# A change to a kernel

A Trainium2 kernel in raw Bass. Each change is traced through the code before it is run; then its result is given, and at the end why.

## The inputs

From the reference program:

~~~python
kernel_name = 'mk_early_fusion_d2_tok_img768_r4_2fbfd4'
~~~

The reference program's inputs, by name, type and shape:

~~~text
x: float32 [16, 3, 96, 96]
txt: float32 [16, 77, 192]
L0_tok_conv_w: float32 [192, 3, 16, 16]
L0_tok_conv_b: float32 [192]
L0_tok_pos_table: float32 [1024, 192]
L0_attn_memory: float32 [8, 192]
L0_attn_Wq: float32 [192, 192]
L0_attn_bq: float32 [192]
L0_attn_Wk: float32 [192, 192]
L0_attn_bk: float32 [192]
L0_attn_Wv: float32 [192, 192]
L0_attn_bv: float32 [192]
L0_attn_Wo: float32 [192, 192]
L0_attn_bo: float32 [192]
L0_ffn_scale: float32 [192]
L0_ffn_gate_w: float32 [16, 192]
L0_ffn_gate_b: float32 [16]
L0_ffn_w1: float32 [16, 192, 384]
L0_ffn_b1: float32 [16, 384]
L0_ffn_w2: float32 [16, 192, 192]
L0_ffn_b2: float32 [16, 192]
L1_attn_w_qkv: float32 [576, 192]
L1_attn_w_g0: float32 [288, 96]
L1_attn_w_g1: float32 [288, 96]
L1_attn_w_proj: float32 [192, 192]
L1_attn_b_proj: float32 [192]
L1_ffn_wq: float32 [192, 192]
L1_ffn_bq: float32 [192]
L1_ffn_wk: float32 [192, 192]
L1_ffn_bk: float32 [192]
L1_ffn_wv: float32 [192, 192]
L1_ffn_bv: float32 [192]
L1_ffn_wo: float32 [192, 192]
L1_ffn_bo: float32 [192]
L1_ffn_ln1_g: float32 [192]
L1_ffn_ln1_b: float32 [192]
L1_ffn_ln2_g: float32 [192]
L1_ffn_ln2_b: float32 [192]
L1_ffn_fc1_w: float32 [768, 192]
L1_ffn_fc1_b: float32 [768]
L1_ffn_fc2_w: float32 [192, 768]
L1_ffn_fc2_b: float32 [192]
L1_ffn_r_ln_g: float32 [192]
L1_ffn_r_ln_b: float32 [192]
L1_ffn_r_in_w: float32 [128, 192]
L1_ffn_r_in_b: float32 [128]
L1_ffn_r_o1_w: float32 [128, 256]
L1_ffn_r_o1_b: float32 [128]
L1_ffn_r_o2_w: float32 [64, 128]
L1_ffn_r_o2_b: float32 [64]
L1_ffn_r_o3_w: float32 [4, 64]
L1_ffn_r_o3_b: float32 [4]
L1_ffn_lra_down: float32 [3, 64, 192]
L1_ffn_lra_up: float32 [3, 192, 64]
~~~

## The kernel

This version passes the check below. Parts that the changes do not touch are left out, as marked.

~~~python
from contextlib import ExitStack
import numpy as np
import concourse.bass as bass
from concourse import mybir
ALU = mybir.AluOpType
ACT = mybir.ActivationFunctionType
AX = mybir.AxisListType
F32 = mybir.dt.float32
F32R = mybir.dt.float32r
U32 = mybir.dt.uint32
I32 = mybir.dt.int32
B = 16
# ... lines 13 to 24 left out
E, TOPK, I = 16, 4, 192
# ... lines 26 to 30 left out
        self.sem, self.per = sem, per
# ... lines 32 to 45 left out
def done(s, it, n):
    return s.sem, s.per * (it + 1) + n + 1
def before(n, ring, per):
    return n - ring if n >= ring else max(m for m in range(per) if m % ring == n % ring) - per
def credit(eng, *sems):
    for s in sems:
        eng.sem_inc(s.sem, s.per)
def settle(eng, S):
    eng.sem_inc(S.settled, 1)
# ... lines 55 to 80 left out
class X:
    rows = 128
    halves = 2
    steps = STEPS // halves
    tokens = B // halves * N
    cap = tokens + rows
    blocks = (tokens * TOPK + E * (rows - 1)) // rows
    wide = 3 * I
    spare = blocks - -(-tokens * TOPK // rows)
    dump = E * cap
# ... lines 91 to 101 stand in the diff
    nx, t0, at = X.blocks, TABLE * h, slice(X.blocks * h, X.blocks * (h + 1))
    if part == 0:
        nv.tensor_tensor(S.tat[:, h, :], T.full[0:1, h, :], S.bands[0:1, h, :], ALU.add).then_inc(S.tails_ok, 1)
        nv.tensor_tensor(T.over, bc(T.full[:, h, :].unsqueeze(2), [N, E, E]), bc(S.steps[0:N, :].unsqueeze(1), [N, E, E]), ALU.is_gt
                         ).then_inc(S.table, 1)
        dve.wait_ge(S.table, t0 + 2)
        nv.tensor_reduce(T.nb[:], T.over, AX.X, ALU.add).then_inc(S.table, 1)
        dve.wait_ge(S.table, t0 + 3)
        nv.tensor_tensor(T.below, S.upto[0:N, :, :], bc(T.nb[:].unsqueeze(1), [N, E, E]), ALU.mult).then_inc(S.table, 1)
        dve.wait_ge(S.table, t0 + 4)
        nv.tensor_reduce(T.cum[:], T.below, AX.X, ALU.add).then_inc(S.table, 1)
    if part == 1:
        dve.wait_ge(S.table, t0 + 5)
        nv.tensor_tensor(T.le[:], bc(T.cum[0:1, :].unsqueeze(1), [1, nx, E]), bc(S.iota[0:1, 0:nx].unsqueeze(2), [1, nx, E]), ALU.is_le
                         ).then_inc(S.table, 1)
        dve.wait_ge(S.table, t0 + 6)
        nv.tensor_reduce(T.eb[:], T.le[:], AX.X, ALU.add).then_inc(S.table, 1)
        dve.wait_ge(S.table, t0 + 7)
        nv.tensor_tensor(T.le[:], T.le[:], bc(T.cum[0:1, :].unsqueeze(1), [1, nx, E]), ALU.mult).then_inc(S.table, 1)
    if part == 2:
        dve.wait_ge(S.table, t0 + 8)
        nv.tensor_reduce(T.start[:], T.le[:], AX.X, ALU.max).then_inc(S.table, 1)
        nv.tensor_scalar(T.ew[:], T.eb[:], float(E - 1), float(X.wide), ALU.min, ALU.mult).then_inc(S.table, 1)
        nv.tensor_tensor(T.first[:], T.cum[:], T.nb[:], ALU.subtract).then_inc(S.table, 1)
        dve.wait_ge(S.table, t0 + 11)
        nv.scalar_tensor_tensor(out=S.shift[:, h, :], in0=T.first[:], scalar=float(X.rows), in1=S.bands[0:N, h, :], op0=ALU.mult,
                                op1=ALU.subtract).then_inc(S.shift_ok, 1)
        nv.tensor_tensor(T.inner[:], S.iota[0:1, 0:nx], T.start[:], ALU.subtract).then_inc(S.table, 1)
        nv.tensor_copy(S.wat[:, at], T.ew[:]).then_inc(S.table_ok, 1)
        dve.wait_ge(S.table, t0 + 12)
        nv.tensor_scalar(T.inner[:], T.inner[:], float(X.rows), None, ALU.mult).then_inc(S.table, 1)
        dve.wait_ge(S.table, t0 + 13)
        nv.scalar_tensor_tensor(out=T.row[:], in0=T.eb[:], scalar=float(X.cap), in1=T.inner[:], op0=ALU.mult, op1=ALU.add
                                ).then_inc(S.table, 1)
        dve.wait_ge(S.table, t0 + 14)
        nv.tensor_scalar(S.rat[:, at], T.row[:], float(h * X.half), None, ALU.add).then_inc(S.table_ok, 1)
def scattered(nc, dram, S, it, c0, c1):
    for c in range(c0, c1):
        j, k = it * G + c // TOPK, c % TOPK
        nc.gpsimd.indirect_dma_start(
            out=dram.xs, out_offset=bass.IndirectOffsetOnAxis(ap=S.pos[:, j, k:k + 1], axis=0),
            in_=S.t[:, j, :], in_offset=None).then_inc(S.sent[it], 16)
def collected(nc, pool, dram, S, it, c0, c1):
    if it >= 2:
        pool.wait_ge(S.mixed, G * TOPK * (it - 1))
    for c in range(c0, c1):
        j, k = c // TOPK, c % TOPK
        nc.gpsimd.indirect_dma_start(
            out=S.yk[:, it % 2, j, k, :], out_offset=None, in_=dram.ys[it // X.steps],
            in_offset=bass.IndirectOffsetOnAxis(ap=S.place[:, it * G + j, k:k + 1], axis=0)).then_inc(S.got[it], 16)
# ... lines 152 to 179 left out
def attn0_phase(nc, dram, S):
    with ExitStack() as ctx:
        def sb(name, shape, dt=F32):
            return ctx.enter_context(nc.sbuf_tensor("a0_" + name, shape, dt))
        def sem(name, per):
            return counted(nc, ctx, "a0_" + name, per)
# ... lines 186 to 190 left out
        S.w1h, S.w1l = sb("w1h", [LO, 3 * D], F32R), sb("w1l", [LO, 3 * D], F32R)
        S.w2hh, S.w2l = sb("w2hh", [2 * HI, 3 * D], F32R), sb("w2l", [HI, 3 * D], F32R)
# ... lines 193 to 202 left out
        e4, s4, r4, w4 = sb("e4", [N, G, TOPK]), sb("s4", [N, G]), sb("r4", [N, G]), sb("w4", [N, G, TOPK])
# ... lines 204 to 208 left out
        SC, PT, O1, O2, H0, H1 = range(6)
        att = Tiles(nc, ctx, "a0_att", bank[3:6], ["dve", "act", "act", "dve", "dve", "dve"])
        T1, T2, LG, RK = range(4)
        rout = Tiles(nc, ctx, "a0_rout", bank[6:8], ["act", "dve", "dve", "dve"])
        mean1_ok, mean2_ok = sem("mean1_ok", 2 * G), sem("mean2_ok", 2 * G)
        rstd1_ok, root2_ok = sem("rstd1_ok", 2), sem("root2_ok", 6)
        xn_ok, xh_ok, t_ok, ta_ok, hx_ok = sem("xn_ok", G), sem("xh_ok", 2), sem("t_ok", 2), sem("ta_ok", 2), sem("hx_ok", G)
        whole_ok, rest_ok = (ctx.enter_context(nc.semaphore("a0_" + n)) for n in ("whole_ok", "rest_ok"))
        mx_ok, exp_ok, sum_ok, rec_ok, p_ok = (sem(n, 1) for n in ("mx_ok", "exp_ok", "sum_ok", "rec_ok", "p_ok"))
        TOP, E4, IDX, IDXF, OH, MASK, CARRY, S4, R4, SHARE, OHS, POSF, POS, PICKS = 0, 4, 5, 9, 10, 11, 12, 16, 17, 18, 19, 20, 21, 22
        picked, e4x_ok = sem("picked", PICKS), sem("e4x_ok", 1)
        KT = CHANNELS * PATCH * PATCH // 128
        ODD = 64
        n_patches, n_conv = STEPS * KT * G * NP, KT * D
        patches = S.wa[:, 0:n_patches].rearrange("p (s k n) -> p s k n", s=STEPS, k=KT)
        conv = S.wa[:, n_patches:n_patches + n_conv].rearrange("p (k n) -> p k n", k=KT)
        pos = S.wa[0:ODD + NP, n_patches + n_conv:n_patches + n_conv + D]
        convb = S.wa[0:ODD + NP, n_patches + n_conv + D:n_patches + n_conv + 2 * D]
        one = lambda name: ctx.enter_context(nc.semaphore("a0_" + name))
        patches_in, txt_in = [one(f"patches_in{i}") for i in range(STEPS)], [one(f"txt_in{i}") for i in range(STEPS)]
        pos_in, pos_ok, tok_ps, tok_ok, ident0, later_in = (one(n) for n in ("pos_in", "pos_ok", "tok_ps", "tok_ok", "ident0", "later_in"))
        block = ctx.enter_context(nc.Block())
        def rows(it):
            return S.H[0:N, :, :].rearrange("p b d -> p (b d)")[:, bass.ds(it * (G * D), G * D)].rearrange(
# ... lines 233 to 237 left out
        def steps(eng, lead, body, tail):
# ... lines 239 to 241 left out
            tail(STEPS - 1)
        @block.tensor
        def _(pe):
# ... lines 245 to 267 left out
            def qk(it):
                pe.wait_ge(*proj.copied(it, X1))
                pe.wait_ge(*proj.copied(it, X2))
                for n, col in ((Q1, w.q), (K1, w.k)):
                    for half, (c0, c1) in enumerate(((0, LO), (LO, D))):
                        pe.wait_ge(*proj.free(it, n + half))
                        o = images(proj.bank(n + half)[0:c1 - c0, 0:G * NK])
# ... lines 275 to 301 left out
            def p_transposed(it):
                pe.wait_ge(*done(p_ok, it, 0))
                pe.wait_ge(*att.free(it, PT))
                for j in range(G):
                    m = nc.tensor.transpose(att.bank(PT)[0:NK, j * N:(j + 1) * N], p[:, j, :], S.ident[0:N, 0:N])
                m.then_inc(att.filled.sem, 1)
# ... lines 308 to 326 left out
            def logits(it):
                pe.wait_ge(*rout.copied(it, T1))
                pe.wait_ge(*rout.copied(it, T2))
                pe.wait_ge(*rout.free(it, LG))
                for j in range(G):
                    o = rout.bank(LG)[0:N, j * E:(j + 1) * E]
                    mm(o, tS1[:, j, :], S.w0a[:, w.g:w.g + E], start=True, stop=False)
                    m = mm(o, tS2[0:HI + 1, j, :], S.w0b[:, w.g:w.g + E], start=False, stop=True)
                m.then_inc(rout.filled.sem, 1)
            def ranks(it):
                pe.wait_ge(*done(picked, it, MASK))
                pe.wait_ge(*done(picked, it, CARRY + G - 1))
                pe.wait_ge(*rout.free(it, RK))
                o = rout.bank(RK)[0:N, 0:G * E]
                mm(o, S.ahead[0:N, 0:N], mask[:].rearrange("p g e -> p (g e)"), start=True, stop=False)
                mm(o, S.ones[0:N, 0:N], carry[:].rearrange("p g e -> p (g e)"), start=False, stop=True
                   ).then_inc(rout.filled.sem, 1)
# ... lines 344 to 359 left out
            def t_transposed(it):
                if it == X.steps:
                    pe.wait_ge(S.table, 1)
                pe.wait_ge(*rout.free(it, T2))
                pe.wait_ge(*rout.free(it, T1))
                for m, c0, c1 in ((T1, 0, LO), (T2, LO, D)):
                    for j in range(G):
                        if m == T1:
                            pe.wait_ge(*done((t_ok, ta_ok)[j // 2], it, j % 2))
                        i = nc.tensor.transpose(rout.bank(m)[0:c1 - c0, j * N:(j + 1) * N], t[:, it * G + j, c0:c1], S.ident[0:N, 0:N])
                    i.then_inc(rout.filled.sem, 1)
# ... lines 371 to 387 stand in the diff
                    counts(it // X.steps - 1)
            def tail(it):
                t_transposed(it)
                logits(it)
                ranks(it)
                counts(X.halves - 1)
            steps(pe, lead, body, tail)
        @block.scalar
        def _(act):
            credit(act, *(ts.outs["act"] for ts in (proj, att, rout)), exp_ok, xh_ok, ta_ok, hx_ok, e4x_ok)
# ... lines 398 to 413 left out
            def x_high(it):
                act.wait_ge(*done(proj.filled, it, X1))
                cp(c1h[:, :, 0:N], images(proj.bank(X1)[0:LO, 0:GN]), ACT.Copy).then_inc(xh_ok.sem, 1)
                act.wait_ge(*done(proj.filled, it, X2))
                cp(c2s[0:HI, :, 0:N], images(proj.bank(X2)[0:HI, 0:GN]), ACT.Copy).then_inc(xh_ok.sem, 1)
            def rows_out(it):
                act.wait_ge(*done(root2_ok, it, 5))
                for j in (2, 3):
                    cp(t[:, it * G + j, :], S.H[0:N, it * G + j, :], ACT.Identity, scale=rs2[:, 1, j:j + 1], bias=nm[:, 1, j:j + 1]
                       ).then_inc(ta_ok.sem, 1)
# ... lines 424 to 436 left out
            def v_copy(it):
                act.wait_ge(*done(proj.filled, it, V1))
                act.wait_ge(*done(att.filled, it, O2 - att.filled.per))
                cp(v[:, 2:4, :], proj.bank(V1)[0:NK, 0:2 * D].rearrange("p (g n) -> p g n", g=2), ACT.Copy
                   ).then_inc(proj.out(V1), 1)
            def exp(it):
                act.wait_ge(*att.copied(it, SC))
                cp(p[:], p[:], ACT.Exp, scale=float(D) ** -0.5).then_inc(exp_ok.sem, 1)
            def p_copy(it):
                act.wait_ge(*done(att.filled, it, PT))
                cp(pT[:], images(att.bank(PT)[0:NK, 0:GN]), ACT.Copy).then_inc(att.out(PT), 1)
# ... lines 448 to 450 left out
            def t_copy(it):
                act.wait_ge(*done(rout.filled, it, T1))
                act.wait_ge(*done(rout.filled, it, LG - rout.filled.per))
                cp(tS1[:], images(rout.bank(T1)[0:LO, 0:GN]), ACT.Identity, scale=S.c0a[:, w.cs:w.cs + 1]
                   ).then_inc(rout.out(T1), 1)
            def top_exp(it):
                act.wait_ge(*done(picked, it, E4))
                cp(e4[:], e4[:], ACT.Exp).then_inc(e4x_ok.sem, 1)
            def shifted():
                act.wait_ge(S.experts_in, 16 * 9)
                lin = S.wb[HI:HI + 1, :].rearrange("p (e f) -> p e f", e=E)[:, :, I:2 * I]
                cp(lin, lin, ACT.Copy, bias=1.0).then_inc(S.shifted, 1)
            def lead():
                loads()
                whole()
# ... lines 466 to 482 stand in the diff
                    keep(it - 1)
                o_copy(it)
                if not first:
                    top_exp(it - 1)
                if it == 2:
                    shifted()
            def tail(it):
                rows_out(it)
                t_copy(it)
# ... lines 492 to 494 left out
            steps(act, lead, body, tail)
        @block.gpsimd
        def _(pool):
            credit(pool, rstd1_ok, root2_ok)
            ts, tt = nc.gpsimd.tensor_scalar, nc.gpsimd.tensor_tensor
            def constants():
# ... lines 501 to 508 left out
                for h in range(X.halves):
                    ts(S.bands[:, h, :], S.iota[:, 0:E], float(X.cap), float(h * X.half), ALU.mult, ALU.add).then_inc(S.consts_ok, 1)
                ts(S.steps[:], S.iota[:, 0:E], float(X.rows), None, ALU.mult).then_inc(S.consts_ok, 1)
# ... lines 512 to 530 left out
            def root2(it):
                pool.wait_ge(*done(mean2_ok, it, 2 * G - 1))
                pool.wait_ge(*done(hx_ok, it, -1))
                ts(ve2[:, 0, :], mv2[:, :, 1], 1.0, EPS, ALU.mult, ALU.add).then_inc(root2_ok.sem, 1)
                ts(ve2[:, 1, :], mv2[:, :, 1], 1.0 + EPS, EPS * EPS, ALU.mult, ALU.add).then_inc(root2_ok.sem, 1)
                pool.wait_ge(*done(root2_ok, it, 1))
                tt(rs2[:], ve2[:], S.mhalf[0:N, :].rearrange("p (r g) -> p r g", r=2), ALU.pow).then_inc(root2_ok.sem, 1)
                pool.wait_ge(*done(root2_ok, it, 2))
                tt(mc[:], bc(mv2[:, :, 0].unsqueeze(1), [N, 2, G]), rs2[:], ALU.mult).then_inc(root2_ok.sem, 1)
                ts(up1[:], rs2[:, 0, :], 1.0, None, ALU.add).then_inc(root2_ok.sem, 1)
                pool.wait_ge(*done(root2_ok, it, 3))
                ts(nm[:], mc[:], -1.0, None, ALU.mult).then_inc(root2_ok.sem, 1)
            def scatter(it, c0, c1):
                pool.wait_ge(*done(picked, it, POS))
                scattered(nc, dram, S, it, c0, c1)
# ... lines 546 to 562 stand in the diff
            credit(dve, mean1_ok, mean2_ok, xn_ok, t_ok, *(ts.outs["dve"] for ts in (proj, att, rout)),
                   mx_ok, sum_ok, rec_ok, p_ok, picked)
            nv = nc.vector
            def mean(it, st, m, m_ok):
                src = rows(it)
                for j in range(G):
                    nv.bn_stats(st[:, j, :], src[:, j, :]).then_inc(m_ok.sem, 1)
                dve.wait_ge(*done(m_ok, it, G - 1))
                for j in range(G):
                    nv.bn_aggr(m[:, j, :], st[:, j, :]).then_inc(m_ok.sem, 1)
            def norm(it, m, m_ok, r, r_ok, out, ok):
                src = rows(it)
# ... lines 575 to 590 left out
            def mean1(it):
                dve.wait_ge(tok_ok, 2 * (it + 1))
                dve.wait_ge(txt_in[it], 16)
                mean(it, stats, mv, mean1_ok)
            def norm1(it):
                dve.wait_ge(*done(proj.filled, it, X2 - proj.filled.per))
                norm(it, mv, mean1_ok, rstd, rstd1_ok, xn, xn_ok)
# ... lines 598 to 621 left out
            def v_copy(it):
                dve.wait_ge(*done(att.filled, it, O2 - att.filled.per))
                dve.wait_ge(*done(proj.filled, it, V0))
                nv.tensor_copy(v[:, 0:2, :], proj.bank(V0)[0:NK, 0:2 * D].rearrange("p (g n) -> p g n", g=2)
                               ).then_inc(proj.out(V0), 1)
            def softmax_in(it):
                sc = images(att.bank(SC)[0:N, 0:G * NK])
                dve.wait_ge(*done(att.filled, it, SC))
                nv.tensor_reduce(mx[:], sc, AX.X, ALU.max).then_inc(mx_ok.sem, 1)
                dve.wait_ge(*done(mx_ok, it, 0))
                dve.wait_ge(*done(att.filled, it, PT - att.filled.per))
                nv.tensor_tensor(p[:], sc, bc(mx[:].unsqueeze(2), [N, G, NK]), ALU.subtract).then_inc(att.out(SC), 1)
            def softmax_out(it):
                dve.wait_ge(*done(exp_ok, it, 0))
                nv.tensor_reduce(rs[:], p[:], AX.X, ALU.add).then_inc(sum_ok.sem, 1)
                dve.wait_ge(*done(sum_ok, it, 0))
                nv.reciprocal(ri[:], rs[:]).then_inc(rec_ok.sem, 1)
                dve.wait_ge(*done(rec_ok, it, 0))
                nv.tensor_tensor(p[:], p[:], bc(ri[:].unsqueeze(2), [N, G, NK]), ALU.mult).then_inc(p_ok.sem, 1)
# ... lines 641 to 644 left out
            def residual(it):
                hg = rows(it)
# ... lines 647 to 654 left out
            def rows_out(it):
                dve.wait_ge(*done(mean2_ok, it, 2 * G - 1))
                dve.wait_ge(*done(root2_ok, it, 2))
                for j in (0, 1):
                    nv.tensor_scalar(t[:, it * G + j, :], S.H[0:N, it * G + j, :], mv2[:, j, 0:1], rs2[:, 1, j:j + 1],
                                     ALU.subtract, ALU.mult).then_inc(t_ok.sem, 1)
            def t_copy(it):
                dve.wait_ge(*done(rout.filled, it, T2))
                dve.wait_ge(*done(rout.filled, it, LG - rout.filled.per))
                nv.tensor_scalar(tS2[0:HI, :, :], images(rout.bank(T2)[0:HI, 0:GN]), S.c0b[:, w.cs:w.cs + 1], None, ALU.mult
                                 ).then_inc(rout.out(T2), 1)
            def top4(it):
                dve.wait_ge(*done(rout.filled, it, LG))
                nv.tensor_copy(g[:], images(rout.bank(LG)[0:N, 0:G * E])).then_inc(rout.out(LG), 1)
                dve.wait_ge(*rout.copied(it, LG))
                for j in range(G):
                    nv.max(top[:, j, :], g[:, j, :]).then_inc(picked.sem, 1)
                dve.wait_ge(*done(picked, it, TOP + G - 1))
                nv.tensor_tensor(e4[:], top[:, :, 0:TOPK], bc(top[:, :, 0:1], [N, G, TOPK]), ALU.subtract
                                 ).then_inc(picked.sem, 1)
                for j in range(G):
                    nv.max_index(idx[:, j, :], top[:, j, :], g[:, j, :]).then_inc(picked.sem, 1)
                dve.wait_ge(*done(picked, it, IDX + G - 1))
                nv.tensor_copy(idxf[:], idx[:, :, 0:TOPK]).then_inc(picked.sem, 1)
            def chosen(it):
                dve.wait_ge(*done(picked, it, IDXF))
                nv.tensor_tensor(oh(it), bc(S.iota[0:N, 0:E].unsqueeze(1).unsqueeze(3), [N, G, E, TOPK]),
                                 bc(idxf[:].unsqueeze(2), [N, G, E, TOPK]), ALU.is_equal).then_inc(picked.sem, 1)
                dve.wait_ge(*done(picked, it, OH))
                dve.wait_ge(*done(rout.filled, it, RK - rout.filled.per))
                nv.tensor_reduce(mask[:], oh(it), AX.X, ALU.add).then_inc(picked.sem, 1)
                if it % X.steps:
                    nv.tensor_copy(carry[:, 0, :], count[:]).then_inc(picked.sem, 1)
                else:
                    nv.memset(carry[:, 0, :], 0.0).then_inc(picked.sem, 1)
                dve.wait_ge(*done(picked, it, MASK))
                for j in range(1, G):
                    dve.wait_ge(*done(picked, it, CARRY + j - 1))
                    nv.tensor_tensor(carry[:, j, :], carry[:, j - 1, :], mask[:, j - 1, :], ALU.add).then_inc(picked.sem, 1)
                dve.wait_ge(*done(picked, it, CARRY + G - 1))
                i = nv.tensor_tensor(count[:], carry[:, G - 1, :], mask[:, G - 1, :], ALU.add)
                if it % X.steps == X.steps - 1:
                    i.then_inc(S.count_ok, 1)
            def weights(it):
                dve.wait_ge(*done(e4x_ok, it, 0))
                nv.tensor_reduce(s4[:], e4[:], AX.X, ALU.add).then_inc(picked.sem, 1)
                dve.wait_ge(*done(picked, it, S4))
                nv.reciprocal(r4[:], s4[:]).then_inc(picked.sem, 1)
                dve.wait_ge(*done(picked, it, R4))
                nv.tensor_tensor(S.w4[:, it * G:(it + 1) * G, :], e4[:], bc(r4[:].unsqueeze(2), [N, G, TOPK]), ALU.mult
                                 ).then_inc(picked.sem, 1)
            def positions(it):
                dve.wait_ge(*done(rout.filled, it, RK))
                nv.tensor_tensor(slot[:], images(rout.bank(RK)[0:N, 0:G * E]), bc(S.bands[0:N, it // X.steps, :].unsqueeze(1), [N, G, E]), ALU.add
                                 ).then_inc(rout.out(RK), 1)
                dve.wait_ge(*rout.copied(it, RK))
                nv.tensor_tensor(ohs[:], oh(it), bc(slot[:].unsqueeze(3), [N, G, E, TOPK]), ALU.mult).then_inc(picked.sem, 1)
                dve.wait_ge(*done(picked, it, OHS))
                nv.tensor_reduce(S.posf[:, it * G:(it + 1) * G, :], ohs[:].rearrange("p g e k -> p g k e"), AX.X, ALU.add).then_inc(picked.sem, 1)
                dve.wait_ge(*done(picked, it, POSF))
                nv.tensor_copy(S.pos[:, it * G:(it + 1) * G, :], S.posf[:, it * G:(it + 1) * G, :]).then_inc(picked.sem, 1)
# ... lines 716 to 719 left out
            def lead():
                positioned()
                embedded(0)
                mean1(0)
                embedded(1)
                rest()
                norm1(0)
                embedded(2)
                x_low(0)
                embedded(3)
# ... lines 730 to 758 stand in the diff
                    full(it // X.steps - 1)
                if last:
                    for part in range(3):
                        block_table(nc, dve, S, 0, part)
            def tail(it):
                mean2(it)
                rows_out(it)
                t_copy(it)
                top4(it)
                chosen(it)
                weights(it)
                positions(it)
                full(X.halves - 1)
                dve.wait_ge(*done(picked, STEPS - 1, POS))
            steps(dve, lead, body, tail)
        @block.sync
        def _(sp):
            sp.dma_start(conv, dram.conv).then_inc(patches_in[0], 16)
            for i in range(STEPS):
                sp.dma_start(patches[:, i, :, :], dram.patches[:, i, :, :]).then_inc(patches_in[i], 16)
                sp.dma_start(S.H[NP:N, i * G:(i + 1) * G, :], dram.txt[i * G:(i + 1) * G, :, :].rearrange("b t d -> t b d")
                             ).then_inc(txt_in[i], 16)
            for c in (3, 2, 1, 0):
                e = slice(c * 4 * X.wide, (c + 1) * 4 * X.wide)
                if c == 2:
                    sp.wait_ge(tok_ps, STEPS)
                    sp.wait_ge(tok_ok, 2 * STEPS)
                sp.dma_start(S.wa[:, e], dram.wa[:, e]).then_inc(S.experts_in, 16)
                sp.dma_start(S.wb[0:HI, e], dram.wb[0:HI, e]).then_inc(S.experts_in, 16)
            sp.dma_start(S.wb[HI:HI + 1, :], dram.wb[HI:HI + 1, :]).then_inc(S.experts_in, 16)
            sp.wait_ge(S.consts_ok, S.n_consts)
            for h in range(X.halves):
                for i in range(X.spare):
                    r0 = h * X.half + X.dump + i * X.rows
                    sp.dma_start(dram.xs[r0:r0 + X.rows, :], S.zeros[:]).then_inc(S.zeroed, 16)
            tails(sp, dram, S, 0, 0, E)
def experts_phase(nc, dram, S):
    LIMIT, ALPHA = 7.0, 1.702
    SIG_LIMIT = float(1.0 / (1.0 + np.exp(-ALPHA * LIMIT)))
    R, NB = X.rows, X.halves * X.blocks
# ... lines 799 to 801 left out
    with ExitStack() as ctx:
        def sb(name, shape, dt=F32):
            return ctx.enter_context(nc.sbuf_tensor("ex_" + name, shape, dt))
        def sem(name):
            return ctx.enter_context(nc.semaphore("ex_" + name))
# ... lines 807 to 811 left out
        up = [ctx.enter_context(nc.psum_tensor(f"ex_up{i}", [128, 2, 512], F32)) for i in range(2)]
# ... lines 813 to 822 left out
        def _(sp):
            def load(b):
                row = sp.value_load(S.rat[0:1, b:b + 1], min_val=0, max_val=X.last)
                if b >= RING:
                    sp.wait_ge(xt_ps, (b - RING) // 2 + 1)
                sp.dma_start(xb[:, b % RING, :], dram.xs[bass.ds(row, R), :]).then_inc(x_in[b % RING], 16)
            def store(b):
                sp.wait_ge(y_ok, b // 2 + 1)
                sp.dma_start(dram.ys[b // HB][b % HB * R:(b % HB + 1) * R, :], yb[:, b % RING, :]).then_inc(y_out[b % RING], 16)
            def ready(h):
                sp.wait_ge(S.table_ok, 2 * (h + 1))
                sp.wait_ge(S.zeroed, 16 * (X.halves * X.spare + E * (h + 1)))
                for it in range(X.steps * h, X.steps * (h + 1)):
                    sp.wait_ge(S.sent[it], 16 * G * TOPK)
            ready(0)
# ... lines 838 to 845 stand in the diff
                    load(b + RING)
                if b % 2 and b >= 5:
                    store(b - 5)
                    store(b - 4)
            for b in range(NB - 4, NB):
                store(b)
            for s in range(RING):
                sp.wait_ge(y_out[s], 16 * -(-(NB - s) // RING))
        @block.tensor
        def _(pe):
# ... lines 856 to 869 left out
            def widened(p):
                for h in range(2):
                    b = 2 * p + h
                    at_weight[b] = pe.value_load(S.wat[0:1, b:b + 1], min_val=0, max_val=(E - 1) * X.wide)
# ... lines 874 to 879 left out
                for h in range(2):
                    w, t = at_weight[2 * p + h], slice(h * R, (h + 1) * R)
                    o = up[p % 2][:, h, 0:2 * I]
                    mm(o, x1[:, p % 3, t], S.wa[:, bass.ds(w, 2 * I)], start=True, stop=False)
                    m = mm(o, x2[:, p % 3, t], S.wb[:, bass.ds(w, 2 * I)], start=False, stop=True)
# ... lines 885 to 895 left out
            def narrowed(p):
# ... lines 897 to 900 left out
                for h in range(2):
                    w, t = at_weight.pop(2 * p + h) + 2 * I, slice(h * R, (h + 1) * R)
                    o = yp[:, h * D:(h + 1) * D]
                    mm(o, a1[:, p % 2, t], S.wa[:, bass.ds(w, D)], start=True, stop=False)
                    m = mm(o, a2[:, p % 2, t], S.wb[:, bass.ds(w, D)], start=False, stop=True)
# ... lines 906 to 922 left out
        def _(act):
# ... lines 924 to 942 left out
                cp(yb[:, s:s + 2, :], yp[:, 0:2 * D].rearrange("p (h d) -> p h d", h=2), ACT.Copy).then_inc(y_ok, 1)
            x_copy(0)
            x_copy(1)
            sigmoid(0)
            for p in range(NPAIR):
                if p + 1 < NPAIR:
# ... lines 949 to 954 stand in the diff
        @block.vector
        def _(dve):
            nv = nc.vector
            def gated(p):
                dve.wait_ge(up_ps, p + 1)
                dve.wait_ge(sg_ok, p + 1)
# ... lines 961 to 981 left out
            def places(h):
                dve.wait_ge(S.shift_ok, h + 1)
                js = slice(h * BH, (h + 1) * BH)
                nv.tensor_tensor(ohy, S.oh[:, js, :, :], bc(S.shift[:, h, :].unsqueeze(1).unsqueeze(3), [N, BH, E, TOPK]), ALU.mult
                                 ).then_inc(place, 1)
                dve.wait_ge(place, 3 * h + 1)
                nv.tensor_reduce(moved[:], ohy.rearrange("p g e k -> p g k e"), AX.X, ALU.add).then_inc(place, 1)
                dve.wait_ge(place, 3 * h + 2)
# ... lines 990 to 1002 stand in the diff
                    mixed(nc, dve, S, 0, p - (NPAIR - 7))
        @block.gpsimd
        def _(pool):
            for it in range(X.steps, STEPS):
                scattered(nc, dram, S, it, 0, G * TOPK)
# ... lines 1008 to 1012 left out
def attn1_phase(nc, dram, S):
# ... lines 1014 to 1017 left out
    NU = len(UNITS)
# ... lines 1019 to 1022 left out
    with ExitStack() as ctx:
        def sb(name, shape, dt=F32):
            return ctx.enter_context(nc.sbuf_tensor("a1_" + name, shape, dt))
        def sem(name, per):
            return counted(nc, ctx, "a1_" + name, per)
# ... lines 1028 to 1047 left out
        mx_ok, exp_ok = sem("mx_ok", NU), sem("exp_ok", NU)
        sum_ok, rec_ok, nrm_ok = sem("sum_ok", 2), sem("rec_ok", 2), sem("nrm_ok", 2)
# ... lines 1050 to 1054 left out
        def rows(it):
            return S.H[0:N, :, :].rearrange("p b d -> p (b d)")[:, bass.ds(it * (G * D), G * D)].rearrange(
                "p (b d) -> p b d", b=G)
        def steps(eng, lead, body, tail):
# ... lines 1059 to 1061 left out
            tail(STEPS - 1)
# ... lines 1063 to 1065 left out
        def _(sp):
            for t, src in S.late_loads:
                sp.dma_start(t, src).then_inc(S.late_in, 16)
            sp.wait_ge(S.late_in, 16 * len(S.late_loads))
        @block.tensor
        def _(pe):
# ... lines 1072 to 1245 left out
            def tail(it):
                late_o(it)
                late_h(it)
            steps(pe, lead, body, tail)
        @block.scalar
        def _(act):
# ... lines 1252 to 1260 left out
            def exp(it, n):
                act.wait_ge(*units.copied(it, n))
                pp = p[:, n % SLOTS, :, :]
                cp(pp, pp, ACT.Exp, scale=SCALE).then_inc(exp_ok.sem, 1)
# ... lines 1265 to 1268 left out
            def lead():
# ... lines 1270 to 1273 left out
                for n in range(AHEAD):
                    exp(0, n)
                evac(0, proj, Q1, q[:, 1, :], 128)
                pre_v(0)
            def body(it, first, last):
                for n in range(NU):
                    act.wait_ge(*done(pt_ps, it, n))
                    cp(pT[:, n % 3, :, :], PT[0:N, 0:GN], ACT.Copy).then_inc(pt_out.sem, 1)
                    if n + AHEAD < NU or not last:
                        exp(*unit(it, n + AHEAD))
# ... lines 1284 to 1328 left out
        def _(dve):
            credit(dve, mean_ok, xn_ok, proj.outs["dve"], group.outs["dve"], units.outs["dve"], mx_ok, sum_ok, rec_ok,
# ... lines 1331 to 1335 left out
            def stat(it):
                hg = rows(it)
# ... lines 1338 to 1342 left out
            def norm(it):
                hg = rows(it)
# ... lines 1345 to 1358 left out
            def softmax_in(it, n):
                sc = images(units.bank(n)[0:N, 0:GN])
                dve.wait_ge(*done(units.filled, it, n))
                nv.tensor_reduce(mx[:, n % 2, :], sc, AX.X, ALU.max).then_inc(mx_ok.sem, 1)
                dve.wait_ge(*done(mx_ok, it, n))
# ... lines 1364 to 1366 left out
            def normalise(it, i):
# ... lines 1368 to 1370 left out
                nv.tensor_reduce(rs[:], pp, AX.X, ALU.add).then_inc(sum_ok.sem, 1)
                dve.wait_ge(*done(sum_ok, it, i))
                nv.reciprocal(ri[:], rs[:]).then_inc(rec_ok.sem, 1)
                dve.wait_ge(*done(rec_ok, it, i))
# ... lines 1375 to 1380 left out
            def divide(it, g):
                tile = O[0:N, :].rearrange("p (g h d) -> p g h d", g=G, h=HQ)
                dve.wait_ge(*done(back_ps, it, g))
                nv.reciprocal(den[:], tile[:, :, :, HD]).then_inc(den_ok.sem, 1)
# ... lines 1385 to 1394 left out
            def late_h(it):
                for h in range(2):
                    dve.wait_ge(*done(group.filled, it, HH0 + h))
                    hh = rows(it)[:, 2 * h:2 * h + 2, :]
# ... lines 1399 to 1458 left out
            def tail(it):
                late_o(it)
                late_h(it)
            steps(dve, lead, body, tail)
def ffn1_phase(nc, dram, S):
    HEADS, HD, MLP, RHD = 12, D // 12, 768, 128
    NU, KF = HEADS, MLP // 128
# ... lines 1466 to 1468 left out
    with ExitStack() as ctx:
        def sb(name, shape, dt=F32):
            return ctx.enter_context(nc.sbuf_tensor("f_" + name, shape, dt))
        def sem(name, per):
            return counted(nc, ctx, "f_" + name, per)
# ... lines 1474 to 1501 left out
        mx_ok, exp_ok = sem("mx_ok", NU), sem("exp_ok", NU)
# ... lines 1503 to 1509 left out
        def rows(it):
            return S.H[0:N, :, :].rearrange("p b d -> p (b d)")[:, bass.ds(it * (G * D), G * D)].rearrange(
                "p (b d) -> p b d", b=G)
        def steps(eng, lead, body, tail):
            lead()
            body(0, True, False)
            with eng.Fori(1, STEPS - 1) as it:
                body(it, False, False)
            body(STEPS - 1, False, True)
            tail(STEPS - 1)
# ... lines 1520 to 1522 left out
        def _(sp):
            credit(sp, stored)
            def store(it):
                sp.wait_ge(*late.copied(it, UP + 1))
                settle(sp, S)
                sp.dma_start(dram.out[bass.ds(it * G, G), :, :].rearrange("b t d -> t b d"), rows(it)).then_inc(stored.sem, 16)
# ... lines 1529 to 1531 left out
            steps(sp, lambda: None, body, store)
            sp.wait_ge(*done(stored, STEPS - 1, 15))
        @block.tensor
        def _(pe):
            credit(pe, proj.filled, late.filled, units.filled, pt_ps, pv_ps, back_ps)
            mm = nc.tensor.matmul
            def linear(o, lo, hi, xs):
                mm(o, lo, xs[0], start=True, stop=False)
                return mm(o, hi, xs[1], start=False, stop=True)
# ... lines 1541 to 1752 left out
            def tail(it):
# ... lines 1754 to 1764 left out
            steps(pe, lead, body, tail)
        @block.scalar
        def _(act):
# ... lines 1768 to 1797 left out
            def exp(it, n):
                act.wait_ge(*units.copied(it, n))
                pp = p[:, n % (AHEAD + 1), :, :]
                cp(pp, pp, ACT.Exp, scale=float(HD) ** -0.5).then_inc(exp_ok.sem, 1)
# ... lines 1802 to 1811 left out
            def lead():
# ... lines 1813 to 1819 left out
                for n in range(AHEAD):
                    exp(0, n)
            def body(it, first, last):
                for n in range(NU):
# ... lines 1824 to 1827 left out
                    if n + AHEAD < NU or not last:
                        exp(*unit(it, n + AHEAD))
# ... lines 1830 to 1857 left out
            def tail(it):
# ... lines 1859 to 1864 left out
            steps(act, lead, body, tail)
        @block.gpsimd
        def _(pool):
# ... lines 1868 to 1884 left out
            def out(it):
                pool.wait_ge(*done(out_ok, it, G - 1))
                hg = rows(it)
# ... lines 1888 to 1903 left out
            def tail(it):
                power(it, 2)
                out(it)
            steps(pool, lead, body, tail)
        @block.vector
        def _(dve):
            credit(dve, *mean_ok, x_ok, z_ok, y_ok, proj.outs["dve"], late.outs["dve"], units.outs["dve"],
                   gm_ok, gs_ok, bit_ok, nb_ok, sel_ok, mx_ok, den_ok, o_ok, hh_ok, out_ok)
# ... lines 1912 to 1930 left out
            def pre_x(it):
                dve.wait_ge(*done(xmid_ok, it, -1))
                norm(it, 0, rows(it), xnext, x_ok)
# ... lines 1934 to 1945 left out
            def pre_mean(it):
                dve.wait_ge(*proj.copied(it, R))
                nv.tensor_reduce(gm[:], e[:, :, 1:N], AX.X, ALU.add).then_inc(gm_ok.sem, 1)
# ... lines 1949 to 1958 left out
            def softmax_in(it, n):
                sc = images(units.bank(n)[0:N, 0:GN])
                dve.wait_ge(*done(units.filled, it, n))
                nv.tensor_reduce(mx[:, n % 2, :], sc, AX.X, ALU.max).then_inc(mx_ok.sem, 1)
                dve.wait_ge(*done(mx_ok, it, n))
# ... lines 1964 to 1980 left out
            def divide(it, g):
                tile = O[0:N, :].rearrange("p (g h d) -> p g h d", g=G, h=HQ)
                dve.wait_ge(*done(back_ps, it, g))
                nv.reciprocal(den[:], tile[:, :, :, HD]).then_inc(den_ok.sem, 1)
# ... lines 1985 to 2033 left out
            def late_up(it):
                dve.wait_ge(*done(hx_ok, it, 0))
                for h in range(2):
                    dve.wait_ge(*done(late.filled, it, UP + h))
                    hj = rows(it)[:, 2 * h:2 * h + 2, :]
# ... lines 2039 to 2049 left out
            def body(it, first, last):
                for n in range(NU):
# ... lines 2052 to 2057 left out
                    if n == 0 and not last:
                        stat(it + 1, 0, rows(it + 1))
# ... lines 2060 to 2101 left out
            def tail(it):
# ... lines 2103 to 2113 left out
            steps(dve, lead, body, tail)
def program(nc, dram):
    with ExitStack() as ctx:
        def sb(name, shape, dt=F32):
            return ctx.enter_context(nc.sbuf_tensor(name, shape, dt))
        S = Names()
        S.H = sb("H", [128, B, D])
        S.ident, S.iota, S.mhalf = sb("ident", [128, 128]), sb("iota", [128, X.blocks]), sb("mhalf", [128, 8])
        S.bands = sb("bands", [128, X.halves, E])
        S.steps, S.upto = sb("bsteps", [128, E]), sb("upto", [128, E, E])
        S.ahead, S.ones = sb("ahead", [N, N]), sb("ones", [N, N])
        S.consts_ok = ctx.enter_context(nc.semaphore("consts_ok"))
        S.settled = ctx.enter_context(nc.semaphore("settled"))
        S.weights_in = ctx.enter_context(nc.semaphore("weights_in"))
        o0 = dram.w0a.shape[1]
        S.w0a, S.w0b = sb("w0a", [LO, o0]), sb("w0b", [HI + 1, o0])
        S.c0a, S.c0b = sb("c0a", [LO, 4]), sb("c0b", [HI, 4])
        S.mem1, S.mem2 = sb("mem1", [LO, M]), sb("mem2", [HI, M])
        S.a0_o2, S.a0_tS2 = sb("a0_o2", [HI + 1, G, N]), sb("a0_tS2", [HI + 33, G, N])
        S.place, S.w4 = sb("place", [N, B, TOPK], U32), sb("shares", [N, B, TOPK])
        S.count_ok, S.shift_ok, S.place_ok, S.tails_ok, S.table_ok, S.zeroed, S.experts_in, S.mixed, S.shifted, S.count_ps, S.table = (ctx.enter_context(nc.semaphore(n)) for n in (
            "count_ok", "shift_ok", "place_ok", "tails_ok", "table_ok", "zeroed", "experts_in", "mixed", "shifted", "count_ps", "table"))
        S.sent, S.got = ([ctx.enter_context(nc.semaphore(f"{n}{i}")) for i in range(STEPS)] for n in ("sent", "got"))
        S.w1w, S.w1g = sb("w1w", [D // 2 + 1, 2, 512 + 2 * D]), sb("w1g", [D // 2, 2, 3 * D // 2])
        S.a1_v, S.a1_out1 = sb("a1_v", [N, G, 8, 32]), sb("a1_out1", [D // 2 + 1, GN])
        S.work = sb("work", [128, 2 * G * TOPK * D])
        S.yk = S.work[0:N, :].rearrange("p (r g k d) -> p r g k d", r=2, g=G, k=TOPK)
        with ExitStack() as early:
            def eb(name, shape, dt=F32):
                return early.enter_context(nc.sbuf_tensor("e_" + name, shape, dt))
# ... lines 2144 to 2146 left out
            S.ex_x2, S.ex_a2 = eb("ex_x2", [HI + 1, 3, 2 * X.rows]), eb("ex_a2", [HI + 1, 2, 2 * X.rows])
            S.tat, S.zeros = eb("tat", [1, X.halves, E], I32), eb("zeros", [X.rows, D])
            S.t = eb("t", [N, B, D])
            T = S.tb = Names()
# ... lines 2151 to 2158 left out
            S.fills += [(S.ones[:], 1.0), (S.zeros[:], 0.0), (S.ex_x2[HI:HI + 1, :, :], 1.0), (S.ex_a2[HI:HI + 1, :, :], 1.0)]
# ... lines 2160 to 2166 left out
        S.w4a, S.w4b = sb("w4a", [LO, W4.width]), sb("w4b", [2 * HI, W4.width])
        S.c4a, S.c4b = sb("c4a", [LO, 22]), sb("c4b", [HI, 7])
        S.ro1, S.ro2, S.ro3 = sb("ro1", [128, 2, 128]), sb("ro2", [128, 64]), sb("ro3", [65, 4])
        S.fc2, S.fc2b, S.ones1 = sb("fc2", [128, 6, D]), sb("fc2b", [1, D]), sb("ones1", [1, N])
        S.f_xa2, S.f_o2, S.f_h2 = sb("f_xa2", [2 * HI, GN]), sb("f_o2", [HI + 1, GN]), sb("f_h2", [65, GN])
        S.f_v = sb("f_v", [N, G, 12, 32])
        S.late_fill = [(S.f_v[:], 0.0), (S.f_o2[HI:HI + 1, :], 1.0), (S.f_h2[64:65, :], 1.0),
                       (S.f_v[:, :, :, D // 12:D // 12 + 1], 1.0), (S.ones1[:], 1.0)]
        S.late_loads = [(t[:], d) for t, d in ((S.w4a, dram.w4a), (S.w4b, dram.w4b), (S.c4a, dram.c4a), (S.c4b, dram.c4b),
                                               (S.ro1, dram.ro1), (S.ro2, dram.ro2), (S.ro3, dram.ro3), (S.fc2, dram.fc2),
                                               (S.fc2b, dram.fc2b))]
        S.late_fill_ok = ctx.enter_context(nc.semaphore("late_fill_ok"))
        S.early_ok = ctx.enter_context(nc.semaphore("early_ok"))
        S.e_stats, S.e_mv, S.e_veps, S.e_rstd = sb("e_stats", [N, G, 6]), sb("e_mv", [N, G, 2]), sb("e_veps", [N, G]), sb("e_rstd", [N, G])
        S.e_x, S.e_z = sb("e_x", [N, G, D]), sb("e_z", [N, G, D])
        S.late_in = ctx.enter_context(nc.semaphore("late_in"))
        attn1_phase(nc, dram, S)
        ffn1_phase(nc, dram, S)
def kernel(**inputs):
# ... lines 2186 to 2189 left out
    arrays, dram = {}, Names()
    def give(name, x):
        x = np.ascontiguousarray(x)
        arrays["in_" + name] = x
        return nc.dram_tensor("in_" + name, x.shape, mybir.dt.from_np(x.dtype), kind="ExternalInput").ap()
    patches = a["x"].reshape(B, CHANNELS, GRID, PATCH, GRID, PATCH).transpose(1, 3, 5, 0, 2, 4).reshape(-1, 128, B * NP)
    dram.patches = give("patches", patches.reshape(-1, 128, STEPS, G * NP).transpose(1, 2, 0, 3))
    dram.conv = give("conv", a["L0_tok_conv_w"].reshape(D, -1).T.reshape(-1, 128, D).transpose(1, 0, 2))
    dram.conv_b = give("conv_b", a["L0_tok_conv_b"][None])
# ... lines 2199 to 2203 left out
    dram.pos = give("pos", a["L0_tok_pos_table"][ids])
    dram.txt = give("txt", a["txt"])
    def halves(*cols):
        rows = np.concatenate([np.concatenate([m, b[None]]) for m, b in cols], axis=1)
        return rows[0:LO], rows[LO:D + 1]
    z = np.zeros(D, np.float32)
    w0 = halves((a["L0_attn_Wq"], z), (a["L0_attn_Wk"], z), (a["L0_attn_Wv"], a["L0_attn_bv"]),
                (a["L0_attn_Wo"], a["L0_attn_bo"]), (a["L0_ffn_gate_w"].T, a["L0_ffn_gate_b"]))
    dram.w0a, dram.w0b = give("w0a", w0[0]), give("w0b", w0[1])
    c0 = np.stack([a["L0_attn_bq"], a["L0_attn_bk"], a["L0_ffn_scale"], a["L0_attn_bv"]], axis=1)
    dram.c0a, dram.c0b = give("c0a", c0[0:LO]), give("c0b", c0[LO:D])
    dram.mem = give("mem", a["L0_attn_memory"].T)
# ... lines 2216 to 2218 left out
    dram.wa, dram.wb = give("wa", wx[0:LO]), give("wb", wx[LO:D + 1])
    def heads(m, n, wd):
        m = m.reshape(m.shape[0], n, -1)
        return np.concatenate([m, np.zeros((*m.shape[0:2], wd - m.shape[2]), np.float32)], axis=2).reshape(m.shape[0], n * wd)
    qkv = a["L1_attn_w_qkv"].T
    rows = np.concatenate([heads(qkv[:, 0:D], 8, 32), heads(qkv[:, D:2 * D], 8, 32), qkv[:, 2 * D:],
                           a["L1_attn_w_proj"].T], axis=1)
    bias = np.concatenate([np.zeros(512 + D, np.float32), a["L1_attn_b_proj"]])[None]
    GDIM = D // 2
    dram.w1w = give("w1w", np.stack([np.concatenate([rows[0:GDIM], np.zeros_like(bias)]), np.concatenate([rows[GDIM:], bias])], axis=1))
    dram.w1g = give("w1g", np.stack([a["L1_attn_w_g0"].T, a["L1_attn_w_g1"].T], axis=1))
    f = {n[len("L1_ffn_"):]: v for n, v in a.items() if n.startswith("L1_ffn_")}
    none = lambda n: np.zeros(n, np.float32)
# ... lines 2232 to 2234 left out
    rows = np.concatenate([f["r_in_w"].T, strips(f["wq"].T), strips(f["wk"].T), f["wv"].T, f["wo"].T, f["fc1_w"].T, down, up], axis=1)
    twice = np.concatenate([rows[LO:D], rows[LO:D]])
    twice[HI, W4.o:W4.o + D] = f["bo"]
    dram.w4a, dram.w4b = give("w4a", rows[0:LO]), give("w4b", twice)
# ... lines 2239 to 2241 left out
    dram.c4a = give("c4a", np.concatenate([per_feature[0:LO], *other], axis=1))
    dram.c4b = give("c4b", np.concatenate([per_feature[LO:D], f["bv"][LO:D, None]], axis=1))
    dram.ro1 = give("ro1", f["r_o1_w"].T.reshape(2, 128, 128).transpose(1, 0, 2))
    dram.ro2 = give("ro2", f["r_o2_w"].T)
    dram.ro3 = give("ro3", np.concatenate([f["r_o3_w"].T, f["r_o3_b"][None]]))
    dram.fc2 = give("fc2", f["fc2_w"].T.reshape(6, 128, D).transpose(1, 0, 2))
    dram.fc2b = give("fc2b", f["fc2_b"][None])
    dram.xs = nc.dram_tensor("xs_scratch", [X.halves * X.half, D], F32, kind="Internal").ap()
    dram.ys = [nc.dram_tensor(f"ys{h}_scratch", [X.blocks * X.rows, D], F32, kind="Internal").ap() for h in range(X.halves)]
    dram.out = nc.dram_tensor("out_0", [B, N, D], F32, kind="ExternalOutput").ap()
# ... lines 2252 to 2254 left out
~~~

## The check

Each version is built for the chip and then run in the instruction-level simulator with its race detector on. The run must end, and the outputs must be finite and agree with the reference within bounds. A version can fail by a data race, a semaphore race, a deadlock, NaN or inf, wrong values, a read of memory that it has not written, or a refusal by the build. The simulator fills memory that was never written with NaN and refuses most reads of bytes that still belong to an earlier tile.

## Change 1, to the kernel above

~~~diff
--- before.py
+++ after.py
@@ -91,11 +91,11 @@
     half = dump + spare * rows
     last = halves * half - rows
     RING = 6
-def tails(sp, dram, S, h, e0, e1):
-    sp.wait_ge(S.tails_ok, h + 1)
+def tails(eng, dram, S, h, e0, e1):
+    eng.wait_ge(S.tails_ok, h + 1)
     for e in range(e0, e1):
-        tail = sp.value_load(S.tat[0:1, h, e:e + 1], min_val=0, max_val=h * X.half + X.dump)
-        sp.dma_start(dram.xs[bass.ds(tail, X.rows), :], S.zeros[:]).then_inc(S.zeroed, 16)
+        tail = eng.value_load(S.tat[0:1, h, e:e + 1], min_val=0, max_val=h * X.half + X.dump)
+        eng.dma_start(dram.xs[bass.ds(tail, X.rows), :], S.zeros[:]).then_inc(S.zeroed, 16)
 TABLE = 14
 def block_table(nc, dve, S, h, part):
     nv, T = nc.vector, S.tb
@@ -371,17 +371,19 @@
             def body(it, first, last):
                 scores(it)
                 values(it)
+                if not first:
+                    t_transposed(it - 1)
                 if not last:
                     transposed(it + 1, proj, X1, xn, xn_ok)
+                p_transposed(it)
                 if not first:
-                    t_transposed(it - 1)
-                p_transposed(it)
+                    logits(it - 1)
+                if it == 1:
+                    ranks(0)
                 if not last:
                     qk(it + 1)
-                if not first:
-                    logits(it - 1)
                 attended(it)
-                if not first:
+                if it > 1:
                     ranks(it - 1)
                 projected(it)
                 if not first and it % X.steps == 0:
@@ -466,17 +468,17 @@
                 x_high(0)
                 qk_copy(0)
             def body(it, first, last):
+                exp(it)
+                if not first:
+                    rows_out(it - 1)
                 v_copy(it)
-                exp(it)
+                if not first:
+                    t_copy(it - 1)
+                if not last:
+                    x_high(it + 1)
+                p_copy(it)
                 if it == 1:
                     later_loads()
-                if not first:
-                    rows_out(it - 1)
-                if not last:
-                    x_high(it + 1)
-                if not first:
-                    t_copy(it - 1)
-                p_copy(it)
                 if not last:
                     qk_copy(it + 1)
                 if not first:
@@ -546,17 +548,16 @@
             constants()
             root1(0)
             root1(1)
+            root2(0)
             root1(2)
-            root2(0)
+            scatter(0, 0, 5)
+            root2(1)
             root1(3)
-            scatter(0, 0, 2)
-            root2(1)
-            scatter(0, 2, 13)
+            scatter(0, 5, 16)
             root2(2)
-            scatter(0, 13, 16)
-            scatter(1, 0, 7)
+            scatter(1, 0, 11)
             root2(3)
-            scatter(1, 7, 16)
+            scatter(1, 11, 16)
             pool.wait_ge(*done(picked, STEPS - 1, POS))
         @block.vector
         def _(dve):
@@ -730,29 +731,32 @@
                 qk_copy(0)
                 dve.wait_ge(S.consts_ok, S.n_consts)
             def body(it, first, last):
-                if not last:
-                    mean1(it + 1)
                 if not first:
                     mean2(it - 1)
                 if not last:
-                    norm1(it + 1)
+                    mean1(it + 1)
                 softmax_in(it)
-                v_copy(it)
                 if not first:
                     rows_out(it - 1)
+                if not last:
+                    norm1(it + 1)
+                v_copy(it)
                 softmax_out(it)
+                if not first:
+                    t_copy(it - 1)
                 if not last:
                     x_low(it + 1)
                 if not first:
-                    t_copy(it - 1)
+                    top4(it - 1)
+                    chosen(it - 1)
+                if it == 1:
+                    positions(0)
                 if not last:
                     qk_copy(it + 1)
-                if not first:
-                    top4(it - 1)
-                    chosen(it - 1)
                 o_copy(it)
                 if not first:
                     weights(it - 1)
+                if it > 1:
                     positions(it - 1)
                 residual(it)
                 if not first and it % X.steps == 0:
@@ -838,8 +842,6 @@
             for b in range(RING):
                 load(b)
             for b in range(NB):
-                if b % 2 and b < 2 * E:
-                    tails(sp, dram, S, 1, b // 2, b // 2 + 1)
                 if b + RING == HB:
                     ready(1)
                 if b + RING < NB:
@@ -949,6 +951,8 @@
                     sigmoid(p + 1)
                 if p + 2 < NPAIR:
                     x_copy(p + 2)
+                if p < E:
+                    tails(act, dram, S, 1, p, p + 1)
                 if p:
                     y_copy(p - 1)
             y_copy(NPAIR - 1)
@@ -990,13 +994,13 @@
                 nv.tensor_tensor(placef[:], moved[:], S.posf[:, js, :], ALU.add).then_inc(place, 1)
                 dve.wait_ge(place, 3 * h + 3)
                 nv.tensor_copy(S.place[:, js, :], placef[:]).then_inc(S.place_ok, 1)
+            for part in range(3):
+                block_table(nc, dve, S, 1, part)
             gated(0)
             for p in range(NPAIR):
                 if p + 1 < NPAIR:
                     gated(p + 1)
                 a_copy(p)
-                if p in (1, 3, 5):
-                    block_table(nc, dve, S, 1, p // 2)
                 if p in (7, 9):
                     places(p // 2 - 3)
                 if NPAIR - 7 <= p < NPAIR - 7 + TOPK:
~~~

### Trace

1. Hunks in order.
 - `tails`: parameter `sp` becomes `eng`; touches S.tails_ok, S.tat, dram.xs, S.zeros, S.zeroed.
 - PE `body`: `t_transposed(it-1)` before `transposed(it+1)`, `logits(it-1)` before `qk(it+1)`, and `ranks(0)` ahead of `qk`/`attended` when it == 1; rings rout, att, proj.
 - ACT `body`: `exp`, `rows_out`, `v_copy`, `t_copy`, `x_high`, `p_copy`, `later_loads` reordered.
 - Pool lead: `root2` and `scatter` reordered, scatter ranges resplit.
 - DVE `body`: `mean2` before `mean1`, `norm1` and `v_copy` later, `top4`/`chosen` before `qk_copy`; `positions(0)` moved ahead of `qk_copy`, `o_copy` and `weights(0)` at it == 1; semaphores picked, rout.outs.
 - SP experts loop: the half-1 `tails` calls are removed.
 - ACT experts loop: `tails(act, ..., 1, p, p+1)` for p < 16.
 - DVE experts: all `block_table(..., 1, part)` before `gated(0)`.

2. `tails` on two queues. `ready(0)` waits `S.zeroed` for 16*(2*spare + 16). Could an ACT tail DMA fill that count early? ACT issues its first tail inside p = 0, after `x_copy(0)`. The data for that copy comes from `load(0)`, which SP issues after `ready(0)`. The wait inside `x_copy` is in lines left out, but any copy of real data has to follow that load. No early fill is shown.

3. Does `ready(1)` wait for tails that need a later load? It runs at b = HB-6. In the old loop the last tail came at b = 31, so the passing code needs HB-6 >= 31, that is HB >= 37. ACT's p = 15 follows `x_copy(17)`, which needs blocks 34 and 35, loaded at b = 28 and 29. No cycle there. Its `y_copy(14)` needs pair 11 stored if yb has six slots; that store is at b = 27, also earlier.

4. `block_table` for h = 1, t0 = 14. `full` supplies count 15, then the parts give 16 to 19, 20 to 22 and 23 to 28. The waits t0+2 to t0+14 (16 to 28) each follow their own producers with the three parts back to back. Nothing in them reads a result of `gated`. S.tails_ok reaches 2 without help from ACT, so `tails` on ACT is not in a cycle. S.wat columns of half 1 are separate from those of half 0.

5. PE ring order. rout is filled T1, T2, LG, RK for it-1: `t_transposed`, `logits`, then `ranks` either early (it == 1) or after `attended`. The order holds in both cases. att is filled SC, PT, O1, O2, H0, H1: `scores`, `p_transposed`, `attended`, `projected`. Also kept. proj goes V, X, Q/K as before.

6. Body 1, can PE reach `ranks(0)`? `scores(1)` lets DVE run `softmax_in(1)`. DVE `rows_out(0)` waits root2_ok from `root2(0)`, which Pool runs after `root1(1)`; `mean2(0)` is DVE's first call of body 1. ACT `rows_out(0)` waits `done(root2_ok, 0, 5)`, and `root2` issues six increments: two `ts`, `tt`, `tt`, `ts`, `ts`. Then `t_transposed(0)` fills T1 and T2. `norm1(2)` needs `root1(2)`, placed after `root2(0)`; its input `mean1(2)` comes right after `mean2(0)`. ACT `t_copy(0)` and DVE `t_copy(0)` drain T1 and T2, so `logits(0)` runs. No cycle so far.

7. Pool reordering. `root2(1)` waits `done(hx_ok, 1, -1)`, all of hx for it 0, produced by ACT around `keep` in body 1 or so (its body is left out). `scatter(0, 0, 5)` waits `done(picked, 0, POS)`, which depends on DVE's `positions(0)` completing.

8. DVE picked count. The indices are `TOP, E4, IDX, IDXF, OH, MASK, CARRY, S4, R4, SHARE, OHS, POSF, POS, PICKS = 0, 4, 5, 9, 10, 11, 12, 16, 17, 18, 19, 20, 21, 22`. picked is one counter with per = 22, credited 22 at the start by `credit(dve, ..., picked)`. `done` returns per*(it+1)+n+1. For it = 0, done(IDXF) = 32, done(MASK) = 34, done(CARRY+3) = 38, done(OHS) = 42, done(POSF) = 43, done(POS) = 44.

9. Body 1 by hand. `top4(0)`: four `max` give 26, e4 gives 27, four `max_index` give 31, idxf gives 32. `chosen(0)`: oh 33, mask 34, carry[0] by memset 35, carry[1..3] 36, 37, 38. The `count` op increments nothing on picked. So 38 stands after `chosen(0)`, and PE `ranks(0)`, which needs 34 and 38, passes and fills RK.

10. Next on DVE in body 1 is now `if it == 1: positions(0)`. Its wait on `done(rout.filled, it, RK)` is met by step 9. `slot` increments rout.out(RK), and the wait on `rout.copied(it, RK)` is met. Then `nv.tensor_tensor(ohs[:], oh(it), ...).then_inc(picked.sem, 1)` raises picked to 39. The next line is `dve.wait_ge(*done(picked, it, OHS))`, a wait for 42.

11. Can anything supply 40, 41 and 42? The three missing increments are S4, R4 and SHARE, made in `weights(0)`: `s4`, `r4` and `S.w4`, each `.then_inc(picked.sem, 1)`. `weights(it - 1)` sits in the same DVE body after `qk_copy` and `o_copy`, behind this very wait. In the old body `weights` ran first: 39, 40, 41, then ohs at 42, so the wait closed. Other engines only wait on picked in the printed lines (PE 34 and 38, Pool 44, ACT `top_exp` done(E4) = 27), and DVE is the engine that credits it. Neither `positions` nor the constants were changed.

12. So DVE stops at picked = 39 wanting 42. PE then stalls on copies that DVE owes (`qk_copy(2)`, `o_copy(1)`), and Pool stands at `scatter(0, 0, 5)` wanting 44. Nothing breaks the wait, and it does not depend on timing.

13. Does a race come first? ACT's `exp` before `v_copy` keeps its `units` of wait: `exp` waits att.copied(SC), `v_copy` waits V1 filled. `x_high(2)` writes c1h only after X1 of it 2 is filled, which PE issues after `scores(1)` and `values(1)`; the Trainium skill states that matmuls complete in program order. `t_copy(0)` keeps its LG wait. `mask` still waits for the previous RK. `mean2` is left out, so its own waits cannot be judged. No printed line shows an earlier race.

14. Weighing: the expert-phase moves look consistent and are never reached. The certain fault on every schedule is in body 1 of attn0: `positions(0)` waits for a picked count that includes the increments of the later `weights(0)` on the same queue. The forecast is a deadlock.

Verdict before the run: it deadlocks (chance of passing: 2 in 100).

### Result

The version deadlocked.

~~~text
DeadlockException: Deadlock detected!
simulate(): machine quiescent with 10 timeline(s) still parked — deadlock:
  Core 0: DVE waits for an instruction of its own.
  The program has branches, so an instruction said to be still to come may never run.
  Core 0: DVE is stuck at I-1266 (TensorReduce, kernel.py:714): a0_picked (Sem147) is 39 and must be >= 42. DVE I-1266 (TensorReduce, kernel.py:714) would add 1, but DVE is stuck at it; 70 more instructions would add to it.
  Core 0: PL is stuck at I-930 (RegisterMove, just before kernel.py:141): a0_picked (Sem147) is 39 and must be >= 44. DVE I-1266 (TensorReduce, kernel.py:714) would add 1, but DVE is stuck at it; 70 more instructions would add to it.
  Core 0: SP is stuck at I-1626 (TensorLoad, kernel.py:97): tails_ok (Sem106) is 0 and must be >= 1. DVE I-1478 (TensorTensor, kernel.py:104) would add 1, but comes 134 instructions after I-1266, where DVE is stuck; 1 more instruction would add to it.
  Core 0: PE is stuck at I-430 (EventSemaphore, just before kernel.py:324): a0_att_dve_out (Sem127) is 9 and must be >= 10. DVE I-1275 (TensorScalarPtr, kernel.py:644) would add 1, but comes 5 instructions after I-1266, w
~~~

## Trying a fix

Steps 10 and 11 found it: `a0_picked` is 39 and DVE wants 42, because `positions(0)` runs ahead of `weights(0)`, whose increments are numbered first. While both calls share one counter with fixed indices, the repair must give them one order everywhere; `positions` first keeps the change's early call.

~~~diff
--- before.py
+++ after.py
@@ -216,5 +216,5 @@
         whole_ok, rest_ok = (ctx.enter_context(nc.semaphore("a0_" + n)) for n in ("whole_ok", "rest_ok"))
         mx_ok, exp_ok, sum_ok, rec_ok, p_ok = (sem(n, 1) for n in ("mx_ok", "exp_ok", "sum_ok", "rec_ok", "p_ok"))
-        TOP, E4, IDX, IDXF, OH, MASK, CARRY, S4, R4, SHARE, OHS, POSF, POS, PICKS = 0, 4, 5, 9, 10, 11, 12, 16, 17, 18, 19, 20, 21, 22
+        TOP, E4, IDX, IDXF, OH, MASK, CARRY, OHS, POSF, POS, S4, R4, SHARE, PICKS = 0, 4, 5, 9, 10, 11, 12, 16, 17, 18, 19, 20, 21, 22
         picked, e4x_ok = sem("picked", PICKS), sem("e4x_ok", 1)
         KT = CHANNELS * PATCH * PATCH // 128
@@ -755,8 +755,8 @@
                     qk_copy(it + 1)
                 o_copy(it)
+                if it > 1:
+                    positions(it - 1)
                 if not first:
                     weights(it - 1)
-                if it > 1:
-                    positions(it - 1)
                 residual(it)
                 if not first and it % X.steps == 0:
@@ -771,8 +771,8 @@
                 top4(it)
                 chosen(it)
+                positions(it)
                 weights(it)
-                positions(it)
                 full(X.halves - 1)
-                dve.wait_ge(*done(picked, STEPS - 1, POS))
+                dve.wait_ge(*done(picked, STEPS - 1, SHARE))
             steps(dve, lead, body, tail)
         @block.sync
~~~

For it 0 the waits on OHS and POSF become 39 and 40, POS is 41, and `weights` brings 42 to 44, so the total stays 22 per step. Later steps and the tail keep that order, and the last DVE wait moves to SHARE so that it still covers `S.w4`. The risk is a fault in the reordered later steps or the experts phase, which the deadlock hid; the printed waits show none, so a pass is likely. Chance of passing: 86 in 100.

The patched version passed the check.

The pass confirms the renumbered indices with `positions` ahead of `weights` on the simulator; the patched version was not run on a chip. It cures the fault: each printed DVE wait on `picked` now counts only increments that DVE issues before it, and the early `positions(0)` stays. The one order that the patch gives both calls is needed only while they share one counter with fixed indices; separate counters would be another way. It gives up the place of `weights` before `positions` in later steps and the tail, so `weights` now stands behind the wait for `RK`. No run tested the move of the last wait to `SHARE` alone.

## Why change 1 failed

The rule comes from the code: a counted wait must not include increments that its own engine makes later. Before the change, `weights` ran before `positions` in every step, which protected these lines.

A chip would hang too (not run): the Trainium skill gives VectorE a strict FIFO queue, and the missing increments stand behind the wait.

The trace in hindsight. The forecast was right. Steps 8 to 11 decided it.

Step 12 is false in part: "PE then stalls on copies that DVE owes (`qk_copy(2)`, `o_copy(1)`)". PE's reported wait is only on `a0_att_dve_out`, 9 against 10. The credit of 4, four in body 0 and `SC` of body 1 make 9, so the tenth is `O2`, likely `o_copy(1)`; `qk_copy(2)` is not that wait.

Step 2 rested on an unseen wait in `x_copy`, and step 13 left `mean2` open. The patched version keeps those moves, so its pass settles both doubts for the simulator only.

To carry over. When a call moves ahead of another on the same engine and both raise one counted semaphore with fixed indices, recount the value at each wait. Check that no wait on that engine needs increments issued behind it on the same queue, and that waits on other engines still cover the results they stand for.
